# A change to a kernel

A Trainium2 kernel in raw Bass. Each change is traced through the code before it is run; then its result is given, and at the end why.

## The inputs

From the reference program:

~~~python
kernel_name = 'mk_xattn_seq_d4_seqx_r2_28bf42'
~~~

The reference program's inputs, by name, type and shape:

~~~text
x: float32 [4, 1024, 512]
ctx_2048: float32 [4, 64, 1024]
mask_S_fk1: float32 [1024]
mask_S_fk0: float32 [1024]
L0_xattn_wq: float32 [512, 512]
L0_xattn_wk: float32 [1024, 128]
L0_xattn_wv: float32 [1024, 128]
L0_xattn_wo: float32 [512, 512]
L0_xattn_norm_w: float32 [512]
L1_xattn_Wq: float32 [512, 1024]
L1_xattn_Wk: float32 [1024, 1024]
L1_xattn_Wv: float32 [1024, 1024]
L1_xattn_Wo: float32 [1024, 512]
L1_xattn_bo: float32 [512]
L1_xattn_token_indices_A: int32 [2]
L1_xattn_token_indices_B: int32 [2]
L2_xattn_wq: float32 [512, 512]
L2_xattn_wk: float32 [1024, 128]
L2_xattn_wv: float32 [1024, 128]
L2_xattn_wo: float32 [512, 512]
L2_xattn_norm_w: float32 [512]
L3_xattn_Wq: float32 [512, 1024]
L3_xattn_Wk: float32 [1024, 1024]
L3_xattn_Wv: float32 [1024, 1024]
L3_xattn_Wo: float32 [1024, 512]
L3_xattn_bo: float32 [512]
L3_xattn_token_indices_A: int32 [2]
L3_xattn_token_indices_B: int32 [2]
~~~

## The kernel

This version passes the check below. Parts that the changes do not touch are left out, as marked.

~~~python
from contextlib import ExitStack
import numpy as np
import concourse.bass as bass
from concourse import mybir
F32 = mybir.dt.float32
F32R = mybir.dt.float32r
I32 = mybir.dt.int32
ALU = mybir.AluOpType
ACT = mybir.ActivationFunctionType
AX_X = mybir.AxisListType.X
P = 128
BATCH = 4
TOKENS = 1024
D = 512
DC = D // P
KEYS = 64
CTX = 1024
CC = CTX // P
HEADS = 16
KVH = 4
HD_G = D // HEADS
HK = HEADS * KEYS
KC = HK // P
BLK = 512
NBLK = TOKENS // BLK
TT = BLK // P
HALF = 512
HH = HALF // KEYS
STEPS = 8
PAIRS = 2
ITS = PAIRS * BATCH
G_SCALE = float(np.float32(1.0) / np.sqrt(np.float32(HD_G)))
M_SCALE = 0.125
SUPPRESS = 20.0
EPS = 1e-5
AUX = TT * NBLK * KEYS + DC
def bass_cross_attention_stack(nc, xT, ctxT, wkvM, wkvG, wqG, woG, wqM, woM, normw, bo, masks, idx, xs):
    ctx = ExitStack()
    with ctx:
        def sb(name, shape, dt=F32):
            return ctx.enter_context(nc.sbuf_tensor(name, shape, dt))
        def sem(name):
            return ctx.enter_context(nc.semaphore(name))
        sKVM = nc.dram_tensor("s_kvm", (8, BATCH, P, 4 * P), F32, kind="Internal").ap()
        sKVMh = sKVM.rearrange("(a h) b p n -> a h b p n", h=2)
        sKG = nc.dram_tensor("s_kg", (PAIRS, BATCH, P, 2, HK), F32, kind="Internal").ap()
        sVG = nc.dram_tensor("s_vg", (PAIRS, BATCH, P, 2, HK), F32, kind="Internal").ap()
        sWG = nc.dram_tensor("s_wg", (PAIRS, 2, P, 2, DC * D), F32, kind="Internal").ap()
        sAux = nc.dram_tensor("s_aux", (PAIRS, P, AUX), F32, kind="Internal").ap()
# ... lines 50 to 54 left out
        X = [sb(f"x{b}", [P, DC, BLK]) for b in range(NBLK)]
        xhl = sb("xhl", [P, 2, DC, BLK], F32R)
        xqhl = sb("xqhl", [P, 2, 2, BLK], F32R)
        xsq = sb("xsq", [P, 2, BLK])
# ... lines 59 to 63 left out
        ring = sb("ring", [P, 4, BLK])
        kv = sb("kv", [P, 2, 4 * P])
        aux = sb("aux", [P, AUX])
# ... lines 67 to 79 left out
        def bank(name):
            return ctx.enter_context(nc.psum_tensor(name, [P, 512], F32))
        OB = [bank(f"OB{c}") for c in range(4)]
        TB = bank("TB")
        MX = bank("MX")
        SB = [bank(f"SB{i}") for i in range(2)]
        PB = [TB, MX, SB[0], SB[1]]
        names = ("ctx_in repeated kvp kv_evac g_done g_hi g_stage wsp_in wsp_scaled wsp_hi wsp wsp_st "
                 "c_in c_made c_f c_eq c_m1 c_m2 c_sel c_scale bias_a aux_ok aux_st zero idented "
                 "ld_wq ld_vg ld_wo ld_kg ld_x0 ld_x1 ld_aux ld_kv stored0 stored1 "
                 "scores biased maxed evac exped hsummed summed normed trans pt_hi pt_lo mixed ot_hi ot_lo "
                 "outd xnew xb_hi xb_lo qchunk qd q_hi q_lo x_hi x_lo x_sq rmsd meand powd invd "
                 "fold fold_hi fold_lo").split()
        S = {n: sem("s_" + n) for n in names}
        w0_in = [sem(f"s_w0_in{i}") for i in range(2)]
        wg_in = [sem(f"s_wg_in{i}") for i in range(2)]
        kv_st = [sem(f"s_kv_st{i}") for i in range(4)]
        g_st = [sem(f"s_g_st{i}") for i in range(4)]
        ld_ring = [sem(f"s_ld_ring{i}") for i in range(4)]
        block = ctx.enter_context(nc.Block())
        cx = prob[0][:, 0:2, :].rearrange("p a (b n) -> p (a b) n", n=BATCH * KEYS)
        w0 = prob[0][:, 2:4, :].rearrange("p a n -> p (a n)").rearrange("p (s c m) -> p s c m", s=2, c=CC)
        stM = prob[1][:, 0:2, :].rearrange("p a (s b m) -> p (a s) b m", s=2, b=BATCH)
        rep = prob[1][:, 2:4, :].rearrange("p a n -> p (a n)").rearrange("p (s c m) -> p s c m", s=2, c=CC)
        wG = X[0][:, :, :].rearrange("p a n -> p (a n)").rearrange("p (s c m) -> p s c m", s=2, c=CC)
        flatM = foldM[:, :, :, :].rearrange("p s c n -> p (s c n)")
        stK = [flatM[:, i * 2048:(i + 1) * 2048].rearrange("p (s b n) -> p s b n", s=2, b=BATCH) for i in range(2)]
        stV = [flatM[:, i * 2048:(i + 1) * 2048].rearrange("p (s t n) -> p s t n", s=2, t=KC) for i in range(2, 4)]
        stW = [foldN[:, :, 4 * i:4 * i + 4, :] for i in range(2)]
        def diagonals(n, bank, part):
            if n < 4:
                return [(stK[n % 2][32 * r:32 * r + 32, part, :, KEYS * r:KEYS * (r + 1)],
                         bank[32 * r:32 * r + 32, 0:BATCH * KEYS].rearrange("p (b k) -> p b k", k=KEYS))
                        for r in range(4)]
            pieces = []
            for a in range(2):
                for odd in range(2):
                    rows, col = slice(64 * a, 64 * a + 64), HD_G * (2 * odd + a)
                    pieces.append((stV[n % 2][rows, part, odd::2, col:col + HD_G],
                                   bank[rows, 0:P].rearrange("p (g d) -> p g d", d=HD_G)))
            return pieces
        def fold_part(ph, t, part):
            if ph == 2:
                return (PB[t % 4][:, :].rearrange("p (c m) -> p c m", c=DC), foldM[:, part, :, t * P:(t + 1) * P])
            return PB[t % 4][:, :], foldN[:, part, t, :]
        @block.sync
        def _(sp):
            sp.dma_start(cx, ctxT).then_inc(S["ctx_in"], 16)
            for j in range(2):
                sp.dma_start(w0[:, j], wkvM[j]).then_inc(w0_in[j], 16)
            sp.dma_start(small[:, 56:60].bitcast(I32), idx[0].partition_broadcast(P)).then_inc(S["c_in"], 16)
            sp.dma_start(small[:, 60:64].bitcast(I32), idx[1].partition_broadcast(P)).then_inc(S["c_in"], 16)
            sp.dma_start(xsq[:, 0, 0:16], masks).then_inc(S["c_in"], 16)
            sp.dma_start(xsq[:, 0, 16:24], normw).then_inc(S["c_in"], 16)
            sp.dma_start(xsq[:, 0, 24:32], bo).then_inc(S["c_in"], 16)
            sp.dma_start(xs[0:BATCH, 0], xT[:, 0]).then_inc(S["stored0"], 16)
            sp.dma_start(xs[0:BATCH, 1], xT[:, 1]).then_inc(S["stored1"], 16)
            def kv_weights(n, j):
                sp.wait_ge(S["kvp"], n - 1)
                sp.dma_start(w0[:, j % 2], wkvM[n]).then_inc(w0_in[j % 2], 16)
            kv_weights(2, 0)
            kv_weights(3, 3)
            with sp.Fori(1, 8) as g:
                for j in range(4):
                    kv_weights(4 * g + j, j)
            for n in range(4):
                if n >= 2:
                    sp.wait_ge(S["g_done"], 4 * (n - 1))
                sp.dma_start(wG[:, n % 2], wkvG[n // 2, n % 2]).then_inc(wg_in[n % 2], 16)
            for n in range(4):
                if n >= 1:
                    sp.wait_ge(S["wsp"], n)
                sp.dma_start(X[1][:, :, :], (wqG if n % 2 == 0 else woG)[n // 2]).then_inc(S["wsp_in"], 16)
            def body(it, first):
                if first:
                    lp, b, it2 = 0, 0, 0
                    value = lambda factor, plus=0: factor * it + plus
                else:
                    known = {}
                    def value(factor, plus=0):
                        if (factor, plus) not in known:
                            known[factor, plus] = sp.snap(factor * it + plus)
                        return known[factor, plus]
                    lp, b = sp.snap(it // BATCH), (it - BATCH * (it // BATCH)).with_bounds(min_val=0, max_val=BATCH - 1)
                    for factor, plus in ([(16, 16), (32, -23), (16, 0), (16, -8), (32, 0)] + [(16, n - 3) for n in range(4)]
                                         + [(8, n) for n in range(1, 9)] + [(16, n) for n in range(1, 13)]):
                        value(factor, plus)
                if first:
                    sp.wait_ge(S["wsp_st"], 4 * 16)
                    for i in range(4):
                        sp.wait_ge(g_st[i], 4 * 16)
                        sp.wait_ge(kv_st[i], 8 * 16)
                    sp.wait_ge(S["aux_st"], 2 * 16)
                    sp.wait_ge(S["stored0"], 16)
                    sp.wait_ge(S["stored1"], 16)
                else:
                    sp.wait_ge(S["stored0"], value(16))
                    sp.wait_ge(S["stored1"], value(16))
                    sp.wait_ge(S["scores"], value(32, -23))
                sp.dma_start(wq[:, :, :, :].bitcast(F32).rearrange("p s c n -> p s (c n)"), sWG[lp, 0]
                             ).then_inc(S["ld_wq"], 16)
                def ring_load(n, src):
                    if n < 4:
                        if not first:
                            sp.wait_ge(S["fold"], value(16, n - 3))
                    elif n < 12:
                        sp.wait_ge(S["x_lo"], value(8, n - 3))
                        sp.wait_ge(S["x_sq"], value(8, n - 3))
                    else:
                        sp.wait_ge(S["fold"], value(16, n - 11))
                    sp.dma_start(ring[:, n % 4], src).then_inc(ld_ring[n % 4], 16)
                for c in range(DC):
                    ring_load(c, xs[it, 0, :, c, :])
# ... lines 193 to 203 left out
                if not first:
                    sp.wait_ge(S["stored0"], value(16, 16))
                sp.dma_start(X[0][:, :, :], xs[it, 0]).then_inc(S["ld_x0"], 16)
                if not first:
                    sp.wait_ge(S["fold"], value(16))
# ... lines 209 to 211 left out
                if not first:
                    sp.wait_ge(S["xnew"], value(16))
                sp.dma_start(aux[:, :], sAux[lp]).then_inc(S["ld_aux"], 16)
                if not first:
                    sp.wait_ge(S["stored1"], value(16, 16))
                sp.dma_start(X[1][:, :, :], xs[it, 1]).then_inc(S["ld_x1"], 16)
                for t in range(4, KC):
                    ring_load(8 + t, wqM[lp, t])
# ... lines 220 to 224 left out
            with sp.Fori(1, ITS) as it:
                body(it, False)
            sp.wait_ge(S["stored0"], 16 * (ITS + 1))
            sp.wait_ge(S["stored1"], 16 * (ITS + 1))
        @block.tensor
        def _(pe):
            def three(out, a_hi, a_lo, b_hi, b_lo, start, stop):
                pe.matmul(out, a_hi, b_hi, start=start, stop=False)
                pe.matmul(out, a_hi, b_lo, start=False, stop=False)
                return pe.matmul(out, a_lo, b_hi, start=False, stop=stop)
            pe.wait_ge(S["ctx_in"], 16)
            def kv_job(half, j):
                pe.wait_ge(w0_in[j % 2], 16 * (half + 1))
                for c in range(CC):
                    last = pe.matmul(OB[j][:, 0:BATCH * KEYS], w0[:, j % 2, c, :], cx[:, c, :],
                                     start=(c == 0), stop=(c == CC - 1))
                last.then_inc(S["kvp"], 1)
            for j in range(4):
                kv_job(j // 2, j)
            with pe.Fori(1, 8) as g:
                for j in range(4):
                    pe.wait_ge(S["kv_evac"], 4 * g + j - 3)
                    kv_job(2 * g + j // 2, j)
            for lp in range(PAIRS):
                for n in range(8):
                    i = 8 * lp + n
                    pe.wait_ge(S["repeated"], i + 1)
                    if n == 4:
                        pe.wait_ge(wg_in[1], 16 * (lp + 1))
                    if i >= 4:
                        pe.wait_ge(S["g_stage"], i - 3)
                    else:
                        pe.wait_ge(S["kv_evac"], 32)
                    for c in range(CC):
                        lhsT = rep[:, i % 2, c, :]
                        rhs = cx[:, c, :] if n < 4 else wG[:, 1, c, :]
                        out = OB[i % 4][:, 0:BATCH * KEYS if n < 4 else P]
                        last = pe.matmul(out, lhsT, rhs, start=(c == 0), stop=(c == CC - 1))
                    last.then_inc(S["g_done"], 1)
            pe.wait_ge(S["idented"], 4)
            pe.wait_ge(S["g_stage"], 16)
            def q_bound(it, ph, first):
                k = 4 * it + ph
                a = 2 * it + ph
                pe.wait_ge(S["ld_wq"], 16 * (it + 1))
                for c in range(DC):
                    pe.wait_ge(S["x_lo"], 4 * a + c + 1)
                    for j in range(4):
                        if c == 0 and not (first and ph == 0):
# ... lines 274 to 285 left out
                        if c == DC - 1:
                            last.then_inc(S["qd"], 1)
                    pe.wait_ge(S["x_sq"], 4 * a + c + 1)
                    if c == 0 and not first:
                        pe.wait_ge(S["xnew"], 4 * (k - 1))
                    elif c == 0 and ph == 1:
                        pe.wait_ge(S["rmsd"], 1)
                    for tt in range(TT):
                        last = pe.matmul(OB[3][:, tt * DC + c:tt * DC + c + 1], xsq[:, c % 2, tt * P:(tt + 1) * P],
                                         ones, start=True, stop=True)
                    last.then_inc(S["qchunk"], 1)
            def fold_bound(it, ph):
                k = 4 * it + ph
                pe.wait_ge(S["ld_kv"], 16 * (2 * it + ph - 1))
                for t in range(KC):
                    i = 8 * (ph - 2) + t
                    pe.wait_ge(ld_ring[t % 4], 16 * (6 * it + 2 + i // 4 + 1))
                    if t >= 4:
                        pe.wait_ge(S["fold_lo"], 16 * it + i - 3)
# ... lines 305 to 317 left out
                    last.then_inc(S["fold"], 1)
            def transposes(it, ph, t, tail=False):
                k = 4 * it + ph
                pr = prob[(ph - 1) % 2]
# ... lines 322 to 330 left out
                last.then_inc(S["trans"], 1)
            def open_out(it, ph, c, first, tail=False):
                k = 4 * it + ph
                if not (first and ph == 1):
                    pe.wait_ge(S["xnew"], 4 * (k - 2) + c + 1)
                if c == 3 and ph < 2 and not tail:
                    pe.wait_ge(S["rmsd"], 2 * it + ph + 1)
            def product(it, ph, t, first, tail=False):
                k = 4 * it + ph
                pe.wait_ge(S["pt_lo"], 8 * (k - 1) + t + 1)
# ... lines 341 to 365 left out
            def out_part(it, ph, j, part, first):
                a = 2 * it + ph - 1
                pe.wait_ge(S["ot_lo"], 4 * a + j + 1)
                if j == 0:
                    pe.wait_ge(S["ld_wo"], 16 * (it + 1))
                for c in (2 * part, 2 * part + 1):
                    if j == 0:
                        open_out(it, ph, c, first)
                    last = three(OB[c][:, :], wo[:, 0, j, c * P:(c + 1) * P], wo[:, 1, j, c * P:(c + 1) * P],
                                 oT[:, 0, j % 2, :], oT[:, 1, j % 2, :], j == 0, j == 3)
                    if j == 3:
                        last.then_inc(S["outd"], 1)
            def scores(it, ph, u):
# ... lines 379 to 407 left out
                last.then_inc(S["scores"], 1)
            def phase(it, ph, first, tail=False):
                out_of = not (first and ph == 0)
                grouped = ph in (1, 2)
                for u in range(STEPS):
                    if out_of:
                        transposes(it, ph, u, tail)
                        if u > 0:
                            product(it, ph, u - 1, first, tail)
                        if grouped and u >= 3:
                            out_part(it, ph, (u - 3) // 2, (u - 3) % 2, first)
                    if not tail:
                        scores(it, ph, u)
                if out_of:
                    product(it, ph, KC - 1, first, tail)
                    if grouped:
                        out_part(it, ph, 2, 1, first)
                        out_part(it, ph, 3, 0, first)
                        out_part(it, ph, 3, 1, first)
            def body(it, first):
                for ph in range(4):
                    if ph < 2:
                        q_bound(it, ph, first)
                    else:
                        fold_bound(it, ph)
                    phase(it, ph, first)
            body(0, True)
            with pe.Fori(1, ITS) as it:
                body(it, False)
            phase(ITS, 0, False, tail=True)
        @block.scalar
        def _(act):
            def kv_store(g, j, first):
                act.wait_ge(S["kv_evac"], 4 * g + j + 1)
                act.dma_start(sKVM[g].rearrange("b p n -> p b n")[:, :, j * P:(j + 1) * P], stM[:, j]
                              ).then_inc(kv_st[j], 16)
            for j in range(4):
                kv_store(0, j, True)
            with act.Fori(1, 8) as g:
                for j in range(4):
                    kv_store(g, j, False)
            act.wait_ge(S["zero"], 2)
            for lp in range(PAIRS):
                for n in range(8):
                    i = 8 * lp + n
                    act.wait_ge(S["g_done"], i + 1)
                    s = n % 2 + 2 * (n // 4)
                    if i >= 8 or n % 4 >= 2:
                        act.wait_ge(g_st[s], 16 * (2 * lp + (n % 4) // 2))
                    for dst, src in diagonals(n, OB[i % 4], 0):
                        last = act.activation(dst, src, ACT.Copy)
                    last.then_inc(S["g_hi"], 1)
                    act.wait_ge(S["g_stage"], i + 1)
                    if n < 4:
                        act.dma_start(sKG[lp].rearrange("b p s n -> p s b n")[:, :, :, n * 256:(n + 1) * 256],
                                      stK[n % 2].bitcast(F32)).then_inc(g_st[s], 16)
                    else:
                        act.dma_start(sVG[lp, n - 4], stV[n % 2].bitcast(F32).rearrange("p s t m -> p s (t m)")
                                      ).then_inc(g_st[s], 16)
            for n in range(4):
                act.wait_ge(S["wsp_scaled"], n + 1)
                if n >= 2:
                    act.wait_ge(S["wsp_st"], 16 * n)
                for c in range(DC):
                    last = act.activation(stW[n % 2][:, 0, c, :], X[1][:, c, :], ACT.Copy)
                last.then_inc(S["wsp_hi"], 1)
                act.wait_ge(S["wsp"], n + 1)
                act.dma_start(sWG[n // 2, n % 2], stW[n % 2].bitcast(F32).rearrange("p s c n -> p s (c n)")
                              ).then_inc(S["wsp_st"], 16)
            def body(it, first):
                for ph in range(4):
                    k = 4 * it + ph
                    if ph < 2:
                        a = 2 * it + ph
                        for c in range(DC):
                            act.wait_ge(ld_ring[c], 16 * (6 * it + ph + 1))
                            if not (first and ph == 0 and c < 2):
                                act.wait_ge(S["qchunk"], 4 * a + c - 1)
                            act.activation(xqhl[:, 0, c % 2, :], ring[:, c, :], ACT.Copy).then_inc(S["x_hi"], 1)
                            act.activation(xsq[:, c % 2, :], ring[:, c, :], ACT.Square).then_inc(S["x_sq"], 1)
                        for j in range(4):
                            act.wait_ge(S["qd"], 4 * a + j + 1)
                            act.activation(qT[:, 0, j, :], PB[j][:, :], ACT.Copy).then_inc(S["q_hi"], 1)
                    else:
                        for t in range(KC):
                            act.wait_ge(S["fold"], 16 * it + 8 * (ph - 2) + t + 1)
                            src, dst = fold_part(ph, t, 0)
                            act.activation(dst, src, ACT.Copy).then_inc(S["fold_hi"], 1)
                    out_of = not (first and ph == 0)
                    grouped = ph in (1, 2)
                    for u in range(STEPS):
                        if out_of:
                            pt_hi(k, u)
                        if grouped and u >= 2 and u % 2 == 0:
                            ot_hi(2 * it + ph - 1, u // 2 - 1)
                        if u == 1 and ph == 0 and not first:
                            store(it - 1, 0)
                        if u == 1 and ph == 1 and not first:
                            store(it - 1, 1)
                        act.wait_ge(S["evac"], 8 * k + u + 1)
                        own = prob[ph % 2][:, u % 4, (u // 4) * HALF:(u // 4 + 1) * HALF]
                        if ph < 2:
                            if u == 0:
                                act.wait_ge(S["invd"], 2 * it + ph + 1)
                            act.activation(own, own, ACT.Exp, scale=inv[ph][:, u % 4:u % 4 + 1]).then_inc(S["exped"], 1)
                        else:
                            act.activation(own, own, ACT.Exp).then_inc(S["exped"], 1)
                    if grouped:
                        ot_hi(2 * it + ph - 1, 3)
                        for c in range(DC):
                            act.wait_ge(S["xnew"], 4 * (k - 1) + c + 1)
                            act.activation(xhl[:, 0, c, :], X[ph - 1][:, c, :], ACT.Copy).then_inc(S["xb_hi"], 1)
            def pt_hi(k, t):
                act.wait_ge(S["trans"], 8 * (k - 1) + t + 1)
                act.activation(pT[:, t % 2, 0, :], TB[:, :], ACT.Copy).then_inc(S["pt_hi"], 1)
            def ot_hi(a, j):
                act.wait_ge(S["mixed"], 4 * a + j + 1)
                act.activation(oT[:, 0, j % 2, :], MX[:, :], ACT.Copy).then_inc(S["ot_hi"], 1)
            def store(it, blk):
                act.wait_ge(S["xnew"], 16 * it + 4 * (3 + blk))
                act.dma_start(xs[it + BATCH, blk], X[blk][:, :, :]).then_inc(S[f"stored{blk}"], 16)
            body(0, True)
            with act.Fori(1, ITS) as it:
# ... lines 531 to 536 left out
        def _(dve):
            def lo_part(out, psum, hi):
                return dve.tensor_tensor(out, psum, hi.bitcast(F32), ALU.subtract)
            dve.memset(stM, 0.0).then_inc(S["zero"], 1)
            dve.memset(flatM.bitcast(F32), 0.0).then_inc(S["zero"], 1)
            dve.memset(small[:, 12:16], -0.5).then_inc(S["idented"], 1)
            dve.memset(gscale, G_SCALE).then_inc(S["idented"], 1)
            dve.memset(ones, 1.0).then_inc(S["idented"], 1)
            dve.wait_ge(S["zero"], 2)
            def kv_stage(g, j, first):
                dve.wait_ge(S["kvp"], 4 * g + j + 1)
                if not first:
                    dve.wait_ge(kv_st[j], 16 * g)
                for r in range(2):
                    rows = slice(64 * r, 64 * r + 64)
                    last = dve.tensor_copy(stM[rows, j, :, 64 * r:64 * r + 64],
                                           OB[j][rows, 0:256].rearrange("p (b k) -> p b k", k=KEYS))
                last.then_inc(S["kv_evac"], 1)
            for j in range(4):
                kv_stage(0, j, True)
            with dve.Fori(1, 8) as g:
                for j in range(4):
                    kv_stage(g, j, False)
            for lp in range(PAIRS):
                for n in range(8):
                    i = 8 * lp + n
                    dve.wait_ge(S["g_hi"], i + 1)
                    for (dst, src), (hi, _) in zip(diagonals(n, OB[i % 4], 1), diagonals(n, OB[i % 4], 0)):
                        last = lo_part(dst, src, hi)
                    last.then_inc(S["g_stage"], 1)
            for n in range(4):
                dve.wait_ge(S["wsp_in"], 16 * (n + 1))
                if n == 0:
                    dve.wait_ge(S["c_in"], 5 * 16)
                for c in range(DC):
                    last = dve.tensor_scalar(X[1][:, c, :], X[1][:, c, :],
                                             xsq[:, 0, 16 + 4 * (n // 2) + c:17 + 4 * (n // 2) + c] if n % 2 == 0
                                             else 1.0, None, ALU.mult)
                last.then_inc(S["wsp_scaled"], 1)
                dve.wait_ge(S["wsp_scaled"], n + 1)
                dve.wait_ge(S["wsp_hi"], n + 1)
                for c in range(DC):
                    last = lo_part(stW[n % 2][:, 1, c, :], X[1][:, c, :], stW[n % 2][:, 0, c, :])
                last.then_inc(S["wsp"], 1)
            dve.tensor_copy(xsq[:, 1, 0:8], small[:, 56:64].bitcast(I32)).then_inc(S["c_f"], 1)
            dve.tensor_scalar(xsq[:, 0, 32:48], xsq[:, 0, 0:16], SUPPRESS, -SUPPRESS, ALU.mult, ALU.add
                              ).then_inc(S["c_scale"], 1)
            dve.wait_ge(S["c_f"], 1)
            dve.wait_ge(S["c_scale"], 1)
            dve.wait_ge(S["c_made"], 2)
            keys = ring[:, 0, 0:2 * KEYS].rearrange("p (w k) -> p w k", w=2)
            for lp in range(PAIRS):
                sel = [ring[:, 1, i * KEYS:(i + 1) * KEYS] for i in range(8)]
                if lp:
                    dve.wait_ge(S["bias_a"], 16 * lp)
                for m in range(2):
                    for s in range(2):
# ... lines 594 to 610 left out
                if lp:
                    dve.wait_ge(S["aux_st"], 16 * lp)
                for t in range(TT * NBLK):
                    dve.tensor_scalar(bias[:, t, :], selB, xsq[:, 0, 40 + t:41 + t], None, ALU.mult
                                      ).then_inc(S["bias_a"], 1)
                dve.wait_ge(S["bias_a"], 8 * (2 * lp + 1))
                dve.wait_ge(S["c_sel"], lp + 1)
                for t in range(TT * NBLK):
                    dve.scalar_tensor_tensor(out=bias[:, t, :], in0=sel[3], scalar=xsq[:, 0, 32 + t:33 + t],
                                             in1=bias[:, t, :], op0=ALU.mult, op1=ALU.add).then_inc(S["bias_a"], 1)
                dve.tensor_copy(bout, xsq[:, 0, 24 + 4 * lp:28 + 4 * lp]).then_inc(S["aux_ok"], 1)
            def pt_lo(k, t):
                dve.wait_ge(S["pt_hi"], 8 * (k - 1) + t + 1)
                lo_part(pT[:, t % 2, 1, :], TB[:, :], pT[:, t % 2, 0, :]).then_inc(S["pt_lo"], 1)
            def ot_lo(a, j):
                dve.wait_ge(S["ot_hi"], 4 * a + j + 1)
                lo_part(oT[:, 1, j % 2, :], MX[:, :], oT[:, 0, j % 2, :]).then_inc(S["ot_lo"], 1)
            def evac(it, ph, u, first):
                k = 4 * it + ph
# ... lines 630 to 646 left out
            def sums(k, ph, u, first):
                dve.wait_ge(S["exped"], 8 * k + u + 1)
                own = prob[ph % 2][:, u % 4, (u // 4) * HALF:(u // 4 + 1) * HALF].rearrange("p (h k) -> p h k", k=KEYS)
                if not (first and ph == 0 and u < 2):
                    dve.wait_ge(S["summed"], 8 * k + u - 1)
                dve.reduce_sum(hsum[u % 2], own, AX_X).then_inc(S["hsummed"], 1)
                dve.wait_ge(S["hsummed"], 8 * k + u + 1)
                if not (first and ph == 0 and u < 2):
                    dve.wait_ge(S["normed"], 8 * k + u - 1)
                dve.reciprocal(rsum[u % 2], hsum[u % 2]).then_inc(S["summed"], 1)
            def xnew(it, ph, c):
                k = 4 * it + ph
                blk = (ph - 1) % 2
                dve.wait_ge(S["outd"], 4 * (k - 1) + c + 1)
                if ph in (1, 2):
                    if c == 0:
                        dve.wait_ge(S[f"ld_x{blk}"], 16 * (it + 1))
                    dve.tensor_tensor(X[blk][:, c, :], OB[c][:, :], X[blk][:, c, :], ALU.add).then_inc(S["xnew"], 1)
                else:
                    dve.scalar_tensor_tensor(out=X[blk][:, c, :], in0=OB[c][:, :], scalar=bout[:, c:c + 1],
                                             in1=X[blk][:, c, :], op0=ALU.add, op1=ALU.add).then_inc(S["xnew"], 1)
            def body(it, first):
                for ph in range(4):
                    k = 4 * it + ph
                    if ph < 2:
                        a = 2 * it + ph
                        for j in range(4):
                            dve.wait_ge(S["q_hi"], 4 * a + j + 1)
                            lo_part(qT[:, 1, j, :], PB[j][:, :], qT[:, 0, j, :]).then_inc(S["q_lo"], 1)
                            if j == 1:
                                dve.wait_ge(S["qchunk"], 4 * a + 4)
                                dve.reduce_sum(ssum, OB[3][:, 0:TT * DC].rearrange("p (t c) -> p t c", c=DC), AX_X
                                               ).then_inc(S["rmsd"], 1)
                                dve.wait_ge(S["rmsd"], a + 1)
                                dve.tensor_scalar(inv[ph], ssum, 1.0 / D, EPS, ALU.mult, ALU.add
                                                  ).then_inc(S["meand"], 1)
                    else:
                        for t in range(KC):
                            dve.wait_ge(S["fold_hi"], 16 * it + 8 * (ph - 2) + t + 1)
                            (src, hi), (_, lo) = fold_part(ph, t, 0), fold_part(ph, t, 1)
                            lo_part(lo, src, hi).then_inc(S["fold_lo"], 1)
                    out_of = not (first and ph == 0)
                    grouped = ph in (1, 2)
                    for u in range(STEPS):
                        if out_of:
                            pt_lo(k, u)
                        if grouped and u >= 2 and u % 2 == 0:
                            ot_lo(2 * it + ph - 1, u // 2 - 1)
                        evac(it, ph, u, first)
                        if u > 0:
                            sums(k, ph, u - 1, first)
                    sums(k, ph, STEPS - 1, first)
                    if grouped:
                        ot_lo(2 * it + ph - 1, 3)
                    if out_of:
                        for c in range(DC):
                            xnew(it, ph, c)
# ... lines 704 to 711 left out
        def _(pool):
            pool.iota(ring[:, 0, 0:KEYS], [[1, KEYS]], base=0, channel_multiplier=0,
                      allow_small_or_imprecise_dtypes=True).then_inc(S["c_made"], 1)
            pool.iota(ring[:, 0, KEYS:2 * KEYS], [[1, KEYS]], base=-KEYS, channel_multiplier=0,
                      allow_small_or_imprecise_dtypes=True).then_inc(S["c_made"], 1)
            pool.memset(ident[:, :], 0.0).then_inc(S["powd"], 1)
            pool.wait_ge(S["powd"], 1)
            pool.affine_select(out=ident[:, :], in_=ident[:, :], compare_op=ALU.not_equal, fill=1.0, base=0,
                               pattern=[[-1, P]], channel_multiplier=1).then_inc(S["idented"], 1)
            pool.wait_ge(S["ctx_in"], 16)
            for i in range(8 * PAIRS):
                n = i % 8
                if n == 0:
                    pool.wait_ge(wg_in[0], 16 * (i // 8 + 1))
                if i >= 2:
                    pool.wait_ge(S["g_done"], i - 1)
                if n < 4:
                    src, times, width = wG[:, 0, :, n * HD_G:(n + 1) * HD_G], 4, HD_G
                else:
                    src, times, width = cx[:, :, (n - 4) * KEYS:(n - 3) * KEYS], 2, KEYS
                pool.tensor_copy(rep[:, i % 2].rearrange("p c (r m) -> p c r m", r=times),
                                 src.unsqueeze(2).broadcast_to([P, CC, times, width])).then_inc(S["repeated"], 1)
            for lp in range(PAIRS):
                pool.wait_ge(S["aux_ok"], lp + 1)
                pool.wait_ge(S["bias_a"], 16 * (lp + 1))
                pool.dma_start(sAux[lp], aux[:, :]).then_inc(S["aux_st"], 16)
            pool.wait_ge(S["idented"], 4)
            def body(it, first):
                for ph in range(4):
                    k = 4 * it + ph
                    a = 2 * it + ph
                    if ph < 2:
                        for c in range(DC):
                            pool.wait_ge(S["x_hi"], 4 * a + c + 1)
                            if not (first and ph == 0 and c < 2):
                                pool.wait_ge(S["qchunk"], 4 * a + c - 1)
                            pool.tensor_tensor(xqhl[:, 1, c % 2, :], ring[:, c, :], xqhl[:, 0, c % 2, :].bitcast(F32),
                                               ALU.subtract).then_inc(S["x_lo"], 1)
                        pool.wait_ge(S["meand"], a + 1)
                        pool.tensor_tensor(inv[ph], inv[ph], mhalf, ALU.pow).then_inc(S["powd"], 1)
                        pool.wait_ge(S["powd"], a + 2)
                        pool.tensor_tensor(inv[ph], inv[ph], gscale, ALU.mult).then_inc(S["invd"], 1)
                    for u in range(STEPS):
                        own = prob[ph % 2][:, u % 4, (u // 4) * HALF:(u // 4 + 1) * HALF
                                           ].rearrange("p (h k) -> p h k", k=KEYS)
                        pool.wait_ge(S["summed"], 8 * k + u + 1)
                        pool.tensor_tensor(own, own, rsum[u % 2].unsqueeze(2).broadcast_to([P, HH, KEYS]), ALU.mult
                                           ).then_inc(S["normed"], 1)
                    if ph in (1, 2):
                        for c in range(DC):
                            pool.wait_ge(S["xb_hi"], 4 * (2 * it + ph - 1) + c + 1)
                            pool.tensor_tensor(xhl[:, 1, c, :], X[ph - 1][:, c, :], xhl[:, 0, c, :].bitcast(F32),
                                               ALU.subtract).then_inc(S["xb_lo"], 1)
            body(0, True)
            with pool.Fori(1, ITS) as it:
                body(it, False)
def _chunked(w):
    return w.reshape(-1, P, w.shape[1]).transpose(1, 0, 2)
def kernel(**inputs):
# ... lines 771 to 793 left out
    for name, a in data.items():
        a = _np.ascontiguousarray(a)
        arrays[f"in_{name}_dram"] = a
        args.append(nc.dram_tensor(f"in_{name}_dram", a.shape, _mybir.dt.from_np(a.dtype), kind="ExternalInput").ap())
    shape = (ITS + BATCH, NBLK, P, DC, BLK)
    args.append(nc.dram_tensor("out_0_dram", shape, _mybir.dt.float32, kind="ExternalOutput").ap())
    bass_cross_attention_stack(nc, *args)
    r = _run(nc, [arrays], core_ids=[0])
    xs = r.results[0]["out_0_dram"]
    return _np.ascontiguousarray(xs[ITS:].transpose(0, 1, 4, 3, 2)).reshape(BATCH, TOKENS, D)
~~~

## The check

Each version is built for the chip and then run in the instruction-level simulator with its race detector on. The run must end, and the outputs must be finite and agree with the reference within bounds. A version can fail by a data race, a semaphore race, a deadlock, NaN or inf, wrong values, a read of memory that it has not written, or a refusal by the build. The simulator fills memory that was never written with NaN and refuses most reads of bytes that still belong to an earlier tile.

## Change 1, to the kernel above

~~~diff
--- before.py
+++ after.py
@@ -84,7 +84,7 @@
         MX = bank("MX")
         SB = [bank(f"SB{i}") for i in range(2)]
         PB = [TB, MX, SB[0], SB[1]]
-        names = ("ctx_in repeated kvp kv_evac g_done g_hi g_stage wsp_in wsp_scaled wsp_hi wsp wsp_st "
+        names = ("ctx_in repeated kvp kv_evac g_done g_hi g_stage wsp_in wsp_scaled wsp_hi wsp "
                  "c_in c_made c_f c_eq c_m1 c_m2 c_sel c_scale bias_a aux_ok aux_st zero idented "
                  "ld_wq ld_vg ld_wo ld_kg ld_x0 ld_x1 ld_aux ld_kv stored0 stored1 "
                  "scores biased maxed evac exped hsummed summed normed trans pt_hi pt_lo mixed ot_hi ot_lo "
@@ -95,6 +95,7 @@
         wg_in = [sem(f"s_wg_in{i}") for i in range(2)]
         kv_st = [sem(f"s_kv_st{i}") for i in range(4)]
         g_st = [sem(f"s_g_st{i}") for i in range(4)]
+        wsp_st = [sem(f"s_wsp_st{i}") for i in range(2)]
         ld_ring = [sem(f"s_ld_ring{i}") for i in range(4)]
         block = ctx.enter_context(nc.Block())
         cx = prob[0][:, 0:2, :].rearrange("p a (b n) -> p (a b) n", n=BATCH * KEYS)
@@ -132,24 +133,21 @@
             sp.dma_start(xsq[:, 0, 0:16], masks).then_inc(S["c_in"], 16)
             sp.dma_start(xsq[:, 0, 16:24], normw).then_inc(S["c_in"], 16)
             sp.dma_start(xsq[:, 0, 24:32], bo).then_inc(S["c_in"], 16)
-            sp.dma_start(xs[0:BATCH, 0], xT[:, 0]).then_inc(S["stored0"], 16)
-            sp.dma_start(xs[0:BATCH, 1], xT[:, 1]).then_inc(S["stored1"], 16)
             def kv_weights(n, j):
                 sp.wait_ge(S["kvp"], n - 1)
                 sp.dma_start(w0[:, j % 2], wkvM[n]).then_inc(w0_in[j % 2], 16)
             kv_weights(2, 0)
             kv_weights(3, 3)
+            for n in range(2):
+                sp.dma_start(wG[:, n], wkvG[0, n]).then_inc(wg_in[n], 16)
             with sp.Fori(1, 8) as g:
                 for j in range(4):
                     kv_weights(4 * g + j, j)
-            for n in range(4):
-                if n >= 2:
-                    sp.wait_ge(S["g_done"], 4 * (n - 1))
-                sp.dma_start(wG[:, n % 2], wkvG[n // 2, n % 2]).then_inc(wg_in[n % 2], 16)
-            for n in range(4):
-                if n >= 1:
-                    sp.wait_ge(S["wsp"], n)
-                sp.dma_start(X[1][:, :, :], (wqG if n % 2 == 0 else woG)[n // 2]).then_inc(S["wsp_in"], 16)
+            sp.dma_start(xs[0:BATCH, 0], xT[:, 0]).then_inc(S["stored0"], 16)
+            sp.dma_start(xs[0:BATCH, 1], xT[:, 1]).then_inc(S["stored1"], 16)
+            for n in range(2):
+                sp.wait_ge(S["g_done"], 4 * (n + 1))
+                sp.dma_start(wG[:, n], wkvG[1, n]).then_inc(wg_in[n], 16)
             def body(it, first):
                 if first:
                     lp, b, it2 = 0, 0, 0
@@ -165,7 +163,8 @@
                                          + [(8, n) for n in range(1, 9)] + [(16, n) for n in range(1, 13)]):
                         value(factor, plus)
                 if first:
-                    sp.wait_ge(S["wsp_st"], 4 * 16)
+                    for i in range(2):
+                        sp.wait_ge(wsp_st[i], 2 * 16)
                     for i in range(4):
                         sp.wait_ge(g_st[i], 4 * 16)
                         sp.wait_ge(kv_st[i], 8 * 16)
@@ -464,27 +463,13 @@
                     else:
                         act.dma_start(sVG[lp, n - 4], stV[n % 2].bitcast(F32).rearrange("p s t m -> p s (t m)")
                                       ).then_inc(g_st[s], 16)
-            for n in range(4):
-                act.wait_ge(S["wsp_scaled"], n + 1)
-                if n >= 2:
-                    act.wait_ge(S["wsp_st"], 16 * n)
-                for c in range(DC):
-                    last = act.activation(stW[n % 2][:, 0, c, :], X[1][:, c, :], ACT.Copy)
-                last.then_inc(S["wsp_hi"], 1)
-                act.wait_ge(S["wsp"], n + 1)
-                act.dma_start(sWG[n // 2, n % 2], stW[n % 2].bitcast(F32).rearrange("p s c n -> p s (c n)")
-                              ).then_inc(S["wsp_st"], 16)
             def body(it, first):
                 for ph in range(4):
                     k = 4 * it + ph
                     if ph < 2:
                         a = 2 * it + ph
-                        for c in range(DC):
-                            act.wait_ge(ld_ring[c], 16 * (6 * it + ph + 1))
-                            if not (first and ph == 0 and c < 2):
-                                act.wait_ge(S["qchunk"], 4 * a + c - 1)
-                            act.activation(xqhl[:, 0, c % 2, :], ring[:, c, :], ACT.Copy).then_inc(S["x_hi"], 1)
-                            act.activation(xsq[:, c % 2, :], ring[:, c, :], ACT.Square).then_inc(S["x_sq"], 1)
+                        for c in range(0 if ph == 0 else 2, DC):
+                            x_hi(it, ph, c, first)
                         for j in range(4):
                             act.wait_ge(S["qd"], 4 * a + j + 1)
                             act.activation(qT[:, 0, j, :], PB[j][:, :], ACT.Copy).then_inc(S["q_hi"], 1)
@@ -504,6 +489,9 @@
                             store(it - 1, 0)
                         if u == 1 and ph == 1 and not first:
                             store(it - 1, 1)
+                        if ph == 0 and u == 6:
+                            x_hi(it, 1, 0, first)
+                            x_hi(it, 1, 1, first)
                         act.wait_ge(S["evac"], 8 * k + u + 1)
                         own = prob[ph % 2][:, u % 4, (u // 4) * HALF:(u // 4 + 1) * HALF]
                         if ph < 2:
@@ -517,6 +505,13 @@
                         for c in range(DC):
                             act.wait_ge(S["xnew"], 4 * (k - 1) + c + 1)
                             act.activation(xhl[:, 0, c, :], X[ph - 1][:, c, :], ACT.Copy).then_inc(S["xb_hi"], 1)
+            def x_hi(it, ph, c, first):
+                a = 2 * it + ph
+                act.wait_ge(ld_ring[c], 16 * (6 * it + ph + 1))
+                if not (first and ph == 0 and c < 2):
+                    act.wait_ge(S["qchunk"], 4 * a + c - 1)
+                act.activation(xqhl[:, 0, c % 2, :], ring[:, c, :], ACT.Copy).then_inc(S["x_hi"], 1)
+                act.activation(xsq[:, c % 2, :], ring[:, c, :], ACT.Square).then_inc(S["x_sq"], 1)
             def pt_hi(k, t):
                 act.wait_ge(S["trans"], 8 * (k - 1) + t + 1)
                 act.activation(pT[:, t % 2, 0, :], TB[:, :], ACT.Copy).then_inc(S["pt_hi"], 1)
@@ -542,42 +537,7 @@
             dve.memset(small[:, 12:16], -0.5).then_inc(S["idented"], 1)
             dve.memset(gscale, G_SCALE).then_inc(S["idented"], 1)
             dve.memset(ones, 1.0).then_inc(S["idented"], 1)
-            dve.wait_ge(S["zero"], 2)
-            def kv_stage(g, j, first):
-                dve.wait_ge(S["kvp"], 4 * g + j + 1)
-                if not first:
-                    dve.wait_ge(kv_st[j], 16 * g)
-                for r in range(2):
-                    rows = slice(64 * r, 64 * r + 64)
-                    last = dve.tensor_copy(stM[rows, j, :, 64 * r:64 * r + 64],
-                                           OB[j][rows, 0:256].rearrange("p (b k) -> p b k", k=KEYS))
-                last.then_inc(S["kv_evac"], 1)
-            for j in range(4):
-                kv_stage(0, j, True)
-            with dve.Fori(1, 8) as g:
-                for j in range(4):
-                    kv_stage(g, j, False)
-            for lp in range(PAIRS):
-                for n in range(8):
-                    i = 8 * lp + n
-                    dve.wait_ge(S["g_hi"], i + 1)
-                    for (dst, src), (hi, _) in zip(diagonals(n, OB[i % 4], 1), diagonals(n, OB[i % 4], 0)):
-                        last = lo_part(dst, src, hi)
-                    last.then_inc(S["g_stage"], 1)
-            for n in range(4):
-                dve.wait_ge(S["wsp_in"], 16 * (n + 1))
-                if n == 0:
-                    dve.wait_ge(S["c_in"], 5 * 16)
-                for c in range(DC):
-                    last = dve.tensor_scalar(X[1][:, c, :], X[1][:, c, :],
-                                             xsq[:, 0, 16 + 4 * (n // 2) + c:17 + 4 * (n // 2) + c] if n % 2 == 0
-                                             else 1.0, None, ALU.mult)
-                last.then_inc(S["wsp_scaled"], 1)
-                dve.wait_ge(S["wsp_scaled"], n + 1)
-                dve.wait_ge(S["wsp_hi"], n + 1)
-                for c in range(DC):
-                    last = lo_part(stW[n % 2][:, 1, c, :], X[1][:, c, :], stW[n % 2][:, 0, c, :])
-                last.then_inc(S["wsp"], 1)
+            dve.wait_ge(S["c_in"], 5 * 16)
             dve.tensor_copy(xsq[:, 1, 0:8], small[:, 56:64].bitcast(I32)).then_inc(S["c_f"], 1)
             dve.tensor_scalar(xsq[:, 0, 32:48], xsq[:, 0, 0:16], SUPPRESS, -SUPPRESS, ALU.mult, ALU.add
                               ).then_inc(S["c_scale"], 1)
@@ -619,6 +579,28 @@
                     dve.scalar_tensor_tensor(out=bias[:, t, :], in0=sel[3], scalar=xsq[:, 0, 32 + t:33 + t],
                                              in1=bias[:, t, :], op0=ALU.mult, op1=ALU.add).then_inc(S["bias_a"], 1)
                 dve.tensor_copy(bout, xsq[:, 0, 24 + 4 * lp:28 + 4 * lp]).then_inc(S["aux_ok"], 1)
+            dve.wait_ge(S["zero"], 2)
+            def kv_stage(g, j, first):
+                dve.wait_ge(S["kvp"], 4 * g + j + 1)
+                if not first:
+                    dve.wait_ge(kv_st[j], 16 * g)
+                for r in range(2):
+                    rows = slice(64 * r, 64 * r + 64)
+                    last = dve.tensor_copy(stM[rows, j, :, 64 * r:64 * r + 64],
+                                           OB[j][rows, 0:256].rearrange("p (b k) -> p b k", k=KEYS))
+                last.then_inc(S["kv_evac"], 1)
+            for j in range(4):
+                kv_stage(0, j, True)
+            with dve.Fori(1, 8) as g:
+                for j in range(4):
+                    kv_stage(g, j, False)
+            for lp in range(PAIRS):
+                for n in range(8):
+                    i = 8 * lp + n
+                    dve.wait_ge(S["g_hi"], i + 1)
+                    for (dst, src), (hi, _) in zip(diagonals(n, OB[i % 4], 1), diagonals(n, OB[i % 4], 0)):
+                        last = lo_part(dst, src, hi)
+                    last.then_inc(S["g_stage"], 1)
             def pt_lo(k, t):
                 dve.wait_ge(S["pt_hi"], 8 * (k - 1) + t + 1)
                 lo_part(pT[:, t % 2, 1, :], TB[:, :], pT[:, t % 2, 0, :]).then_inc(S["pt_lo"], 1)
@@ -718,6 +700,28 @@
             pool.wait_ge(S["powd"], 1)
             pool.affine_select(out=ident[:, :], in_=ident[:, :], compare_op=ALU.not_equal, fill=1.0, base=0,
                                pattern=[[-1, P]], channel_multiplier=1).then_inc(S["idented"], 1)
+            pool.wait_ge(S["c_in"], 5 * 16)
+            for n in range(4):
+                if n:
+                    pool.wait_ge(S["wsp"], n)
+                pool.dma_start(X[1][:, :, :], (wqG if n % 2 == 0 else woG)[n // 2]).then_inc(S["wsp_in"], 16)
+                pool.wait_ge(S["wsp_in"], 16 * (n + 1))
+                if n % 2 == 0:
+                    for c in range(DC):
+                        col = 16 + 4 * (n // 2) + c
+                        last = pool.tensor_tensor(X[1][:, c, :], X[1][:, c, :],
+                                                  xsq[:, 0, col:col + 1].broadcast_to([P, BLK]), ALU.mult)
+                    last.then_inc(S["wsp_scaled"], 1)
+                    pool.wait_ge(S["wsp_scaled"], n // 2 + 1)
+                if n >= 2:
+                    pool.wait_ge(wsp_st[n % 2], 16)
+                pool.tensor_copy(stW[n % 2][:, 0], X[1][:, :, :]).then_inc(S["wsp_hi"], 1)
+                pool.wait_ge(S["wsp_hi"], n + 1)
+                pool.tensor_tensor(stW[n % 2][:, 1], X[1][:, :, :], stW[n % 2][:, 0].bitcast(F32), ALU.subtract
+                                   ).then_inc(S["wsp"], 1)
+                pool.wait_ge(S["wsp"], n + 1)
+                pool.dma_start(sWG[n // 2, n % 2], stW[n % 2].bitcast(F32).rearrange("p s c n -> p s (c n)")
+                               ).then_inc(wsp_st[n % 2], 16)
             pool.wait_ge(S["ctx_in"], 16)
             for i in range(8 * PAIRS):
                 n = i % 8
@@ -736,17 +740,20 @@
                 pool.wait_ge(S["bias_a"], 16 * (lp + 1))
                 pool.dma_start(sAux[lp], aux[:, :]).then_inc(S["aux_st"], 16)
             pool.wait_ge(S["idented"], 4)
+            def x_lo(it, ph, c, first):
+                a = 2 * it + ph
+                pool.wait_ge(S["x_hi"], 4 * a + c + 1)
+                if not (first and ph == 0 and c < 2):
+                    pool.wait_ge(S["qchunk"], 4 * a + c - 1)
+                pool.tensor_tensor(xqhl[:, 1, c % 2, :], ring[:, c, :], xqhl[:, 0, c % 2, :].bitcast(F32),
+                                   ALU.subtract).then_inc(S["x_lo"], 1)
             def body(it, first):
                 for ph in range(4):
                     k = 4 * it + ph
                     a = 2 * it + ph
                     if ph < 2:
-                        for c in range(DC):
-                            pool.wait_ge(S["x_hi"], 4 * a + c + 1)
-                            if not (first and ph == 0 and c < 2):
-                                pool.wait_ge(S["qchunk"], 4 * a + c - 1)
-                            pool.tensor_tensor(xqhl[:, 1, c % 2, :], ring[:, c, :], xqhl[:, 0, c % 2, :].bitcast(F32),
-                                               ALU.subtract).then_inc(S["x_lo"], 1)
+                        for c in range(0 if ph == 0 else 2, DC):
+                            x_lo(it, ph, c, first)
                         pool.wait_ge(S["meand"], a + 1)
                         pool.tensor_tensor(inv[ph], inv[ph], mhalf, ALU.pow).then_inc(S["powd"], 1)
                         pool.wait_ge(S["powd"], a + 2)
@@ -754,6 +761,9 @@
                     for u in range(STEPS):
                         own = prob[ph % 2][:, u % 4, (u // 4) * HALF:(u // 4 + 1) * HALF
                                            ].rearrange("p (h k) -> p h k", k=KEYS)
+                        if ph == 0 and u == 7:
+                            x_lo(it, 1, 0, first)
+                            x_lo(it, 1, 1, first)
                         pool.wait_ge(S["summed"], 8 * k + u + 1)
                         pool.tensor_tensor(own, own, rsum[u % 2].unsqueeze(2).broadcast_to([P, HH, KEYS]), ALU.mult
                                            ).then_inc(S["normed"], 1)
~~~

### Trace

1. Hunks in order.
- Names: `wsp_st` leaves `S`.
- Semaphores: a list `wsp_st[0..1]` is made.
- sync preamble: the `xs` copies (`stored0`, `stored1`) move after the kv weight loop. The first pair of `wG` loads (`wg_in`) moves before it, and the second pair follows `g_done` 4 and 8. The `X[1]` loads go away.
- sync body: it waits for `wsp_st[i]` at 32 each.
- scalar: the weight-split loop is removed. `x_hi` becomes a function, and the chunks 0 and 1 of ph 1 move into ph 0, u 6.
- vector: the kv_stage loops, the g_stage loop and the weight split leave their place. A wait for `c_in` 80 is added, and kv_stage and g_stage reappear after the mask/aux loop.
- gpsimd: the whole weight split (`X[1]`, `stW`, `wsp_*`) is inserted before the `repeated` loop. `x_lo` becomes a function, and its ph 1 chunks 0 and 1 move to ph 0, u 7.

2. `wsp_st` list. Producers are `.then_inc(wsp_st[n % 2], 16)` for n = 0..3, so each reaches 32. The consumers are `pool.wait_ge(wsp_st[n % 2], 16)` at n = 2, 3 and the sync wait for `2 * 16`. When n = 2 waits, only the n = 0 DMA has used slot 0, so 16 means that one DMA has landed. The counts agree.

3. `wG` loads. `wG` is a view of `X[0]`, which is otherwise first loaded in the body, behind `g_st`. The first two loads need no wait. The reload of slot 0 waits for `g_done` 4. The matmul group for i = 3 waited for `repeated` 4, so all four copies out of `wG[:, 0]` are complete. Slot 1 waits for `g_done` 8, after groups i = 4..7 have read it. Each DMA has its own slot semaphore, 16 then 32, against `16 * (lp + 1)`. No overlap arises here.

4. gpsimd weight split, first trip n = 0: `c_in` 80 makes all of `xsq[:, 0, 16:24]` present. The load of `X[1]` is waited for by `wsp_in` 16. The four multiplies scale columns 16..19; `wsp_scaled` reaches 1 and is waited for as `n // 2 + 1`. The hi copy gives `wsp_hi` 1, the lo subtraction gives `wsp` 1, then the store goes out. At n = 1 there is no scale, and `wsp` 1 guards the overwrite of `X[1]`. At n = 2 the columns are 20..23 and `wsp_scaled` is 2. At n = 3 the last value is `wsp` 4. Only the last of four multiplies increments, but each Q7 core works on its own 16 partitions in its own order, so the wait for the last one's increment covers the other three. All operands are SBUF, so the Trainium skill's ban on GpSimd touching PSUM is not met. The `xsq` columns read are not those vector writes (`32:48` of row 0 and `0:8` of row 1).

5. Does this split itself block? It waits for `c_in`, `wsp_in` and its own counters, all supplied by sync's first DMAs or by gpsimd itself. It finishes.

6. Vector order now. After the memsets vector waits for `c_in` 80, then `c_f`, `c_scale` and `c_made` 2. `c_made` comes from the two iotas at the head of gpsimd. The lp = 0 trip ends with `aux_ok` 1 and `bias_a` 16. Lines 594 to 610 are left out and are not needed for what follows. At lp = 1 the printed, unchanged lines are `if lp:` / `dve.wait_ge(S["aux_st"], 16 * lp)`, so vector needs `aux_st` at 16 before writing `bias` again.

7. Who raises `aux_st`? Only `pool.dma_start(sAux[lp], aux[:, :]).then_inc(S["aux_st"], 16)`. Its waits `aux_ok` 1 and `bias_a` 16 are satisfied, but the statement stands after gpsimd's `for i in range(8 * PAIRS)` loop. Can that loop finish while vector is at lp = 1?
- i = 0 needs `wg_in[0]` 16: supplied.
- i = 1 has no further wait.
- i = 2 has `pool.wait_ge(S["g_done"], i - 1)`, that is `g_done` >= 1.

8. Who raises `g_done`? The tensor queue, in its second loop, after all kv jobs. It first runs four kv jobs (`kvp` = 4), then enters `pe.Fori(1, 8)` with `pe.wait_ge(S["kv_evac"], 4 * g + j - 3)`, which at g = 1, j = 0 is `kv_evac` >= 1. Even past that loop, the group i = 0 asks for `kv_evac` 32.

9. Who raises `kv_evac`? Only `last.then_inc(S["kv_evac"], 1)` in vector's `kv_stage`. In the earlier order all 32 evacuations and the 16 g stages preceded the mask loop, so gpsimd could drain its loop and reach the aux store. In the new order `kv_stage(0, 0, True)` stands after both lp trips. `kv_evac` is therefore 0 while vector sits at lp = 1.

10. The ring is closed: vector waits for `aux_st` 16 from gpsimd; gpsimd waits for `g_done` 1 from tensor; tensor waits for `kv_evac` 1 from vector. Does another engine break it? Scalar waits for `kv_evac` 1 in `kv_store`. Sync passes `kvp` 3 and 4 for n = 4, 5, then stops at n = 6 on `kvp` 5. Neither increments any of the three. Engine queues run in program order, so no later instruction of vector or gpsimd can overtake its blocked wait. Could timing avoid it? No. Each wait depends on a count that is zero on every schedule.

11. Could something else be met before the stop? Vector's `ring` scratch is not loaded by sync until the body. `aux` is touched by vector alone until the store. `stM` and `flatM` are zeroed before their users start. The tensor kv jobs write `OB[0..3]`, and nothing reads those banks yet. `stW` is a view of `foldN` and is written only by gpsimd here. No race appears among these printed accesses.

12. The moved `x_hi` and `x_lo`. At it = 0, ph 1, c = 0, a = 1, `x_hi` waits for `ld_ring[0]` 32 and `qchunk` 3. Ph 0 supplies `qchunk` 4, and the ring load waits for `x_lo` 1 and `x_sq` 1, both from ph 0. For c = 1 it waits for `qchunk` 4. These are satisfiable at u 6. gpsimd's half at u 7 follows `x_hi` 5 and 6. The ph 1 loops start at c = 2, so each chunk is counted once. This part closes, though the run does not get there.

13. Weighing: one fault was found, certain on every schedule and located in the preamble. The mask loop was moved ahead of the kv staging while its second trip still depends on a gpsimd store behind the `g_done` waits. The forecast is that vector, gpsimd and tensor stop in a cycle, with sync and scalar starved behind them, and the version fails as a deadlock.

Verdict before the run: it deadlocks (chance of passing: 2 in 100).

### Result

The version deadlocked.

~~~text
DeadlockException: Deadlock detected!
simulate(): machine quiescent with 19 timeline(s) still parked — deadlock:
  core 0 I-3304: parked on SemWait { wait: SyncWait { sync_type: semaphore, id: 103, ant_name: Some("s_kv_evac"), wait_mode: sem_ge_imm, wait_value: Some(1), wait_reg: None }, receive_overhead_ns: 4 }
  core 0 I-4256: parked on SemWait { wait: SyncWait { sync_type: semaphore, id: 121, ant_name: Some("s_aux_st"), wait_mode: sem_ge_imm, wait_value: Some(16), wait_reg: None }, receive_overhead_ns: 7 }
  core 0 I-5784: parked on SemWait { wait: SyncWait { sync_type: semaphore, id: 104, ant_name: Some("s_g_done"), wait_mode: sem_ge_imm, wait_value: Some(1), wait_reg: None }, receive_overhead_ns: 35 }
[cut]
~~~

## Trying a fix

Step 10 found this ring: I-3304 is tensor on s_kv_evac 1, I-4256 vector on s_aux_st 16, I-5784 gpsimd on s_g_done 1; the message is cut. The repair must issue both sAux stores before gpsimd's g_done waits; that keeps vector's masks first.

~~~diff
--- before.py
+++ after.py
@@ -701,4 +701,8 @@
             pool.affine_select(out=ident[:, :], in_=ident[:, :], compare_op=ALU.not_equal, fill=1.0, base=0,
                                pattern=[[-1, P]], channel_multiplier=1).then_inc(S["idented"], 1)
+            for lp in range(PAIRS):
+                pool.wait_ge(S["aux_ok"], lp + 1)
+                pool.wait_ge(S["bias_a"], 16 * (lp + 1))
+                pool.dma_start(sAux[lp], aux[:, :]).then_inc(S["aux_st"], 16)
             pool.wait_ge(S["c_in"], 5 * 16)
             for n in range(4):
@@ -736,8 +740,4 @@
                 pool.tensor_copy(rep[:, i % 2].rearrange("p c (r m) -> p c r m", r=times),
                                  src.unsqueeze(2).broadcast_to([P, CC, times, width])).then_inc(S["repeated"], 1)
-            for lp in range(PAIRS):
-                pool.wait_ge(S["aux_ok"], lp + 1)
-                pool.wait_ge(S["bias_a"], 16 * (lp + 1))
-                pool.dma_start(sAux[lp], aux[:, :]).then_inc(S["aux_st"], 16)
             pool.wait_ge(S["idented"], 4)
             def x_lo(it, ph, c, first):
~~~

Vector's first mask trip needs only c_in and c_made, so gpsimd stores sAux[0], aux_st reaches 16, and the second trip and store follow. Vector then reaches kv_stage, and gpsimd the split and the repeated loop. Counts stay the same, with one store per pair. The risk is a fault hidden so far: an overlap with a left-out view, or sync's left-out order against the earlier x_hi in ph 0. The printed waits look sound, so a pass is likely. Chance of passing: 84 in 100.

The patched version passed the check.

The pass confirms that the ring is gone. The patch cures it, though the split now waits for both mask trips, an overlap given up. "must issue both sAux stores" is too strong: `sAux[0]` alone suffices there, and scalar's queue could issue the stores. "I-3304 is tensor" is unproven; scalar's constant `kv_evac` wait fits better. "needs only c_in and c_made" guessed at left-out lines. It was not run on a chip.

## Why change 1 failed

The deciding rule comes from the code: each queue issues its waits in program order, and a wait whose only increment stands behind a wait on work later in the waiter's own queue is never met. Before the change, `kv_stage` and the g stages came ahead of the mask loop and protected it. A chip would hang too: the Trainium skill's "Debugging Trainium Hangs" page names unsatisfiable semaphore waits as a cause (not run).

The trace in hindsight. The forecast was right. Steps 6 to 10 decided it. One false detail: step 8 says `g_done` is raised "in its second loop"; counting `for j in range(4)`, then `pe.Fori(1, 8)`, it is tensor's third, and the cause is unaffected. The values recount: sync stops at n = 6 on `kvp` 5, and step 12 has `ld_ring[0]` 32 and `qchunk` 3. The patched version keeps the gpsimd weight split and the moved `x_hi` and `x_lo`, so its pass supports steps 4, 5 and 12 in the simulator only. Step 6 calls lines 594 to 610 "not needed", yet the end of the lp = 0 trip passes through them; the parked wait on `aux_st` bears the step out.

To carry over. When a block is moved earlier on one engine's queue, take each wait in it, find the increments that can meet it, and follow what each producer's queue must pass first, until no link returns to work now behind the moved block.
